# A change to a kernel

A Trainium2 kernel in raw Bass. Each change is traced through the code before it is run; then its result is given, and at the end why.

## The inputs

From the reference program:

~~~python
kernel_name = 'mk_gnn_resnorm_d4_gnn_r64_679e37'
~~~

The reference program's inputs, by name, type and shape:

~~~text
x: float32 [20000, 256]
src: int32 [5000]
dst: int32 [5000]
edge_attr_64: float32 [5000, 64]
L0_gnn_Wq: float32 [256, 256]
L0_gnn_bq: float32 [256]
L0_gnn_Wk: float32 [256, 256]
L0_gnn_bk: float32 [256]
L0_gnn_Wv: float32 [256, 256]
L0_gnn_bv: float32 [256]
L0_gnn_Wskip: float32 [256, 256]
L0_gnn_bskip: float32 [256]
L0_gnn_gamma: float32 [256]
L0_gnn_beta_ln: float32 [256]
L1_gnn_W: float32 [256, 256]
L1_gnn_W_e: float32 [64, 256]
L1_gnn_att_src: float32 [8, 32]
L1_gnn_att_dst: float32 [8, 32]
L1_gnn_att_edge: float32 [8, 32]
L1_gnn_bias: float32 [256]
L1_gnn_gamma: float32 [256]
L1_gnn_beta: float32 [256]
L2_gnn_W_in: float32 [256, 256]
L2_gnn_b_in: float32 [256]
L2_gnn_W_agg: float32 [3, 256, 256]
L2_gnn_W_self: float32 [3, 256, 256]
L2_gnn_b_hid: float32 [3, 256]
L2_gnn_W_out: float32 [256, 256]
L2_gnn_b_out: float32 [256]
L3_gnn_W1: float32 [256, 512]
L3_gnn_b1: float32 [512]
L3_gnn_W2: float32 [512, 512]
L3_gnn_b2: float32 [512]
L3_gnn_W3: float32 [512, 256]
L3_gnn_b3: float32 [256]
~~~

## The kernel

This version passes the check below. Parts that the changes do not touch are left out, as marked.

~~~python
from contextlib import ExitStack
import concourse.bass as bass
from concourse import mybir
F32 = mybir.dt.float32
I32 = mybir.dt.int32
U32 = mybir.dt.uint32
BF16 = mybir.dt.bfloat16
ALU = mybir.AluOpType
ACT = mybir.ActivationFunctionType
AX = mybir.AxisListType
P = 128
R = 125
J = 4
C = R * J
D = 256
DB = D // P
EPS = 1e-5
BIG = 1e30
def rows_of(table, n):
    return table[bass.ds(n * C, C), :].rearrange("(j p) d -> p j d", p=R)
def wide(row, j=J):
    return row.unsqueeze(1).broadcast_to([row.shape[0], j, row.shape[1]])
def wait(e, s, value):
    e.wait_ge(s, value)
    e.nop(nofuse=True)
def transposes(e, K, out, rows, blocks, width=P):
    for k in range(blocks):
        for j in range(J):
            last = e.transpose(out[0:width, k, j * R:(j + 1) * R],
                               rows[:, j, k * width:(k + 1) * width], K["ident"][0:R, 0:R])
    return last
def product_T(e, out, w, m, xT, blocks, first=True, last=True):
    for k in range(blocks):
        mm = e.matmul(out, w[:, k, m * P:(m + 1) * P], xT[:, k, :],
                      start=first and k == 0, stop=last and k == blocks - 1)
    return mm
def product_rows(e, out, w, xT, blocks, aggT=None, ident=None):
    for j in range(J):
        if aggT is None:
            for k in range(blocks):
                mm = e.matmul(out[0:R, j, :], xT[:, k, j * R:(j + 1) * R], w[:, k, :],
                              start=k == 0, stop=k == blocks - 1)
        else:
            for m in range(DB):
                half = out[0:R, j, m * P:(m + 1) * P]
                for k in range(blocks):
                    e.matmul(half, xT[:, k, j * R:(j + 1) * R], w[:, k, m * P:(m + 1) * P],
                             start=k == 0, stop=False)
                mm = e.matmul(half, aggT[:, m, j * R:(j + 1) * R], ident[:, :], start=False, stop=True)
    return mm
def agg_rows(e, out, aggT, ident):
    for j in range(J):
        for k in range(DB):
            mm = e.transpose(out[0:R, j, k * P:(k + 1) * P], aggT[:, k, j * R:(j + 1) * R], ident[:, :])
    return mm
# ... lines 56 to 83 left out
def ln_pool(e, K, L, t):
    wait(e, L["s_var"], t)
    e.tensor_scalar(L["vare"][:, :], L["mv"][:, :, 1], EPS, None, ALU.add).then_inc(L["s_vare"], 1)
    e.wait_ge(L["s_vare"], t)
    e.tensor_tensor(L["rstd"][:, :], L["vare"][:, :], K["mhalf"][:, :], ALU.pow).then_inc(L["s_rstd"], 1)
# ... lines 89 to 125 left out
        K[n] = sb(n, [P, m.shape[0] // P, m.shape[1]])
    for n, m in cols.items():
        K[n] = sb(n, [P, m.shape[0] // P])
    for n, m in rows.items():
        K[n] = sb(n, [R, m.shape[0]])
    K["ident"] = sb("ident", [P, P])
# ... lines 132 to 153 left out
def dense(nc, K, A, N, riding):
    chunks = N // C
    RING = 2
    with ExitStack() as ctx:
        sb, ps, sem = scopes(nc, ctx, "dense")
        xr, xb, u, v = (sb(n, [R, J, D]) for n in ("xr", "xb", "u", "v"))
        x1, x2, x3, xres = (sb(n, [R, J, D]) for n in ("x1", "x2", "x3", "xres"))
        t3, o, z = (sb(n, [R, J, D]) for n in ("t3", "o", "z"))
        xT, x2T, x3T = (sb(n, [P, DB, C]) for n in ("xT", "x2T", "x3T"))
# ... lines 163 to 173 left out
        s_x2, s_x2T, s_x2Tc = sem("s_x2"), sem("s_x2T"), sem("s_x2Tc")
# ... lines 175 to 177 left out
        s_z, s_za, s_zr, s_zb, s_out, s_st = (sem(n) for n in ("s_z", "s_za", "s_zr", "s_zb", "s_out", "s_st"))
# ... lines 179 to 227 left out
        def pe_group(e, c, part, g):
# ... lines 229 to 231 left out
            first = g > 0 and groups[g - 1][1] is not xin
# ... lines 233 to 342 left out
        def _(e):
            def front_0(c):
# ... lines 345 to 352 left out
                ln_vector(e, K, LF, 4 * c + 2, u, x1).then_inc(s_x1, 1)
            def front_1(c):
# ... lines 355 to 362 left out
                ln_scale(e, LF, 4 * c + 4, u, x2).then_inc(s_x2, 1)
            def back_1(c):
# ... lines 365 to 372 left out
                ln_scale(e, LB, c + 1, t3, x3).then_inc(s_x3, 1)
# ... lines 374 to 406 left out
        def _(e):
            e.sem_inc(s_st, 1)
            def front_0(c):
# ... lines 410 to 415 left out
                e.tensor_tensor(v[:, :, :], x1[:, :, :], wide(K["bias1"][:, :]), ALU.add).then_inc(s_y, 1)
                e.tensor_tensor(xb[:, :, :], x1[:, :, :], wide(K["beta1"][:, :]), ALU.add).then_inc(s_xb1, 1)
            def front_1(c):
                ln_pool(e, K, LF, 4 * c + 3)
                ln_pool(e, K, LF, 4 * c + 4)
                wait(e, s_x2, c + 1)
                if not isinstance(c, int) or c > 0:
                    wait(e, s_x3, c)
                e.tensor_tensor(t3[:, :, :], x2[:, :, :], wide(K["b_out"][:, :]), ALU.add).then_inc(s_tb, 1)
# ... lines 425 to 442 left out
TILES = 40
# ... lines 444 to 453 left out
def prepare(nc, K, A, S):
    E, N = K["E"], K["N"]
# ... lines 456 to 459 left out
    def stages(ctx):
        sb, ps, sem = scopes(nc, ctx, "prep")
        keyI = sb("keyI", [R, E], I32)
        first = sb("first", [R, E + 1])
# ... lines 464 to 475 left out
        pos, atF, half = sb("pos", [R, TILES]), sb("atF", [R, TILES]), sb("half", [R, TILES])
# ... lines 477 to 540 left out
        def scatter_edges(i, width, points):
            def at_point(e, t, part):
# ... lines 543 to 549 left out
                e.tensor_copy(payE[:, 0:width, :], pay[:, bass.ds(g * width, width), :]).then_inc(s_cE, 1)
# ... lines 551 to 586 left out
        def turn_rows(e, t, part):
            if part == 0:
                e.wait_ge(s_cnt, 1)
                e.dma_start(S["seg"], first[0:2, :]).then_inc(s_line, 16)
# ... lines 591 to 613 left out
        def scatter_nodes(i):
            def at_point(e, t, part):
# ... lines 616 to 621 left out
                e.tensor_copy(payB[:], payN[i][:, bass.ds(g * W, W), :]).then_inc(s_cN, 1)
# ... lines 623 to 630 left out
        def look_up(q):
            idx, name = looks[q]
            def at_point(e, t, part):
                g = t * POINTS + part
                use = g + q * (TILES // W)
                e.tensor_copy(idxE[:], idx[:, bass.ds(g * W, W)]).then_inc(s_cG, 1)
# ... lines 637 to 642 left out
                e.tensor_copy(info[name][:, bass.ds(g * W, W), :], gotB[:]).then_inc(s_copied, 1)
# ... lines 644 to 691 left out
        def degrees(e, t, part):
            if part == 0:
                e.wait_ge(s_pw, 1)
                e.tensor_tensor(dinv[0][:], deg[0][:], half[:], ALU.pow)
                e.tensor_tensor(dinv[1][:], deg[1][:], half[:], ALU.pow).then_inc(s_pd, 1)
# ... lines 697 to 751 left out
LANES = 2
def pipeline(e, base, pairs, load, rest, head=None):
    load(base)
    with e.Fori(base, base + pairs - 1) as i:
        if head:
            head(i)
        load(i + 1)
        rest(i)
    if head:
        head(base + pairs - 1)
    rest(base + pairs - 1)
# ... lines 763 to 771 left out
def before(e, s, i):
    if not isinstance(i, int) or i > 0:
        wait(e, s, i)
def gather(e, table, idx, idxb, buf, n, s_idx, t, s_row):
    e.tensor_copy(idxb[:], idx[:, bass.ds(n * J, J)]).then_inc(s_idx, 1)
    wait(e, s_idx, t)
    for j in range(J):
        e.indirect_dma_start(buf[:, j, :], None, table, bass.IndirectOffsetOnAxis(ap=idxb[:, j:j + 1], axis=0))\
            .then_inc(s_row, 16)
# ... lines 781 to 789 left out
def value_chunk(S, n):
    return S["V"][bass.ds(n, 1)].rearrange("o p k c -> p (o k) c")
def lane_scopes(nc, ctx, name):
    sb, ps, sem = scopes(nc, ctx, name)
    lanes = range(LANES)
# ... lines 795 to 797 left out
def scores0(nc, K, A, S, alpha):
    with ExitStack() as ctx:
        sb, ps, sem, _, _ = lane_scopes(nc, ctx, "sc0")
        ms, ow = sb("ms", [R, J, D]), sb("ow", [R, J, D])
        idxm, idxo = sb("idxm", [R, J], U32), sb("idxo", [R, J], U32)
        msT, owT, qT, vT, prod = (sb(n, [P, DB, C]) for n in ("msT", "owT", "qT", "vT", "prod"))
        pA, pB = ps("pA", [P, DB, 512]), ps("pB", [P, DB, 512])
        s_im, s_io, s_rm, s_ro, s_T, s_Tc, s_q, s_qc, s_k, s_v, s_pr, s_vc, s_al, s_alc, s_st = (
            sem(n) for n in ("s_im", "s_io", "s_rm", "s_ro", "s_T", "s_Tc", "s_q", "s_qc", "s_k", "s_v",
                             "s_pr", "s_vc", "s_al", "s_alc", "s_st"))
        block = ctx.enter_context(nc.Block())
        pairs = K["E"] // C // LANES
        lanes = range(LANES)
        @block.sync
        def _(e):
            with e.Fori(0, pairs) as i:
                for u in lanes:
                    wait(e, s_vc[u], i + 1)
                    e.dma_start(value_chunk(S, i * LANES + u), vT[u][:]).then_inc(s_st[u], 16)
# ... lines 817 to 819 left out
        def _(e):
            for u in lanes:
                e.sem_inc(s_st[u], 1)
            def load(i):
                for u in lanes:
                    before(e, s_T[u], i)
                    n = i * LANES + u
                    gather(e, A["x"], K["srcU"][0], idxm[u], ms[u], n, s_im[u], i + 1, s_rm[u])
                    gather(e, A["x"], K["dstU"][0], idxo[u], ow[u], n, s_io[u], i + 1, s_ro[u])
            pipeline(e, 0, pairs, load, lambda i: None)
        @block.tensor
        def _(e):
            for u in lanes:
                e.sem_inc(s_alc[u], 1)
            with e.Fori(0, pairs) as i:
                for u in lanes:
# ... lines 836 to 839 left out
                    transposes(e, K, pB[u], ow[u], DB).then_inc(s_T[u], 1)
                for u in lanes:
                    e.wait_ge(s_Tc[u], i + 1)
# ... lines 843 to 848 left out
                for u in lanes:
# ... lines 850 to 852 left out
                    mm.then_inc(s_v[u], 1)
# ... lines 854 to 861 left out
        def _(e):
            with e.Fori(0, pairs) as i:
                for u in lanes:
                    e.wait_ge(s_T[u], i + 1)
                    e.activation(msT[u][:], pA[u][:, :, 0:C], ACT.Copy)
                    e.activation(owT[u][:], pB[u][:, :, 0:C], ACT.Copy).then_inc(s_Tc[u], 1)
# ... lines 868 to 872 left out
                for u in lanes:
                    e.wait_ge(s_v[u], i + 1)
# ... lines 875 to 893 left out
def scores1(nc, K, A, S, alpha, adst):
    with ExitStack() as ctx:
# ... lines 896 to 898 left out
        msT, owT, vT = (sb(n, [P, DB, C]) for n in ("msT", "owT", "vT"))
        eaT = sb("eaT", [64, C])
        pA, pB = ps("pA", [P, DB, 512]), ps("pB", [P, DB, 512])
        s_im, s_ie, s_rm, s_re, s_lin, s_T, s_Tc, s_To, s_Toc, s_al, s_v, s_vc, s_alc, s_st = (
            sem(n) for n in ("s_im", "s_ie", "s_rm", "s_re", "s_lin", "s_T", "s_Tc", "s_To", "s_Toc", "s_al",
                             "s_v", "s_vc", "s_alc", "s_st"))
        block = ctx.enter_context(nc.Block())
        pairs = K["E"] // C // LANES
        lanes = range(LANES)
        @block.sync
        def _(e):
            def load(i):
                for u in lanes:
                    before(e, s_To[u], i)
                    e.dma_start(ow[u][:], rows_of(S["X1"], i * LANES + u)).then_inc(s_lin[u], 16)
            def store(i):
                for u in lanes:
                    wait(e, s_vc[u], i + 1)
                    e.dma_start(value_chunk(S, i * LANES + u), vT[u][:]).then_inc(s_st[u], 16)
# ... lines 918 to 921 left out
        def _(e):
            for u in lanes:
                e.sem_inc(s_st[u], 1)
            def load(i):
                for u in lanes:
                    before(e, s_T[u], i)
                    n = i * LANES + u
                    gather(e, S["X1"], K["m1s"], idxm[u], ms[u], n, s_im[u], i + 1, s_rm[u])
                    gather(e, A["edge_attr_64"], K["ordU"], idxe[u], ea[u], n, s_ie[u], i + 1, s_re[u])
            pipeline(e, 0, pairs, load, lambda i: None)
        @block.tensor
        def _(e):
            for u in lanes:
                e.sem_inc(s_alc[u], 1)
            with e.Fori(0, pairs) as i:
                for u in lanes:
# ... lines 938 to 941 left out
                    transposes(e, K, pB[u], ea[u], 1, 64).then_inc(s_T[u], 1)
                for u in lanes:
                    e.wait_ge(s_lin[u], i * 16 + 16)
                    e.wait_ge(s_Tc[u], i + 1)
# ... lines 946 to 948 left out
                    mm.then_inc(s_v[u], 1)
# ... lines 950 to 960 left out
        def _(e):
            with e.Fori(0, pairs) as i:
                for u in lanes:
                    e.wait_ge(s_T[u], i + 1)
                    e.activation(msT[u][:], pA[u][:, :, 0:C], ACT.Copy)
                    e.activation(eaT[u][:], pB[u][0:64, 0, 0:C], ACT.Copy).then_inc(s_Tc[u], 1)
# ... lines 967 to 969 left out
                for u in lanes:
                    e.wait_ge(s_v[u], i + 1)
                    e.wait_ge(s_st[u], i * 16 + 1)
                    e.activation(vT[u][:], pA[u][:, :, 0:C], ACT.Copy).then_inc(s_vc[u], 1)
# ... lines 974 to 981 left out
def softmax(nc, K, name, H, seg, alpha, adst):
    E = K["E"]
# ... lines 984 to 988 left out
        al, fr, mm, sg = alpha[0:H, :], far[0:H, :], m[0:H, :], seg[0:H, :]
# ... lines 990 to 1025 left out
def layer0_rows(nc, K, A, S, seg, attn):
    with ExitStack() as ctx:
        sb, ps, sem, sb1, sem1 = lane_scopes(nc, ctx, "l0")
        ow, xb, y, v, x1 = (sb(n, [R, J, D]) for n in ("ow", "xb", "y", "v", "x1"))
        idxb = sb("idxb", [R, J], U32)
        owT, vT, agg = (sb(n, [P, DB, C]) for n in ("owT", "vT", "agg"))
        carry = sb1("carry", [P, DB])
        pT, pE = ps("pT", [P, DB, 512]), ps("pE", [P, DB, 512])
        pR = [p[:, :, :].rearrange("p a (b d) -> p (a b) d", d=D) for p in pE]
        L = [ln_buffers(lambda n, s, u=u: sb1(f"{n}{u}", s), lambda n, u=u: sem1(f"{n}{u}"), "l0")
             for u in range(LANES)]
        s_idx, s_row, s_lin, s_T, s_Tc, s_ex, s_ag, s_r, s_u, s_g, s_xb, s_t, s_x1, s_st = (
            sem(n) for n in ("s_idx", "s_row", "s_lin", "s_T", "s_Tc", "s_ex", "s_ag", "s_r", "s_u",
                             "s_g", "s_xb", "s_t", "s_x1", "s_st"))
        block = ctx.enter_context(nc.Block())
        pairs = K["E"] // C // LANES
        lanes = range(LANES)
        parts = ((0, True), (pairs, False))
        @block.sync
        def _(e):
            def store(i):
                for u in lanes:
                    wait(e, s_x1[u], i + 1)
                    e.dma_start(rows_of(S["X1"], i * LANES + u), x1[u][:]).then_inc(s_st[u], 16)
            def load(i):
                for u in lanes:
                    before(e, s_ag[u], i)
                    e.dma_start(vT[u][:], value_chunk(S, i * LANES + u)).then_inc(s_lin[u], 16)
            for base, msg in parts:
                pipeline(e, base, pairs, load if msg else (lambda i: None), store)
# ... lines 1056 to 1058 left out
        def _(e):
            for u in lanes:
                e.sem_inc(s_st[u], 1)
            for base, msg in parts:
                def load(i):
                    for u in lanes:
                        before(e, s_T[u], i)
                        before(e, s_xb[u], i)
                        gather(e, A["x"], K["dstU"][0] if msg else K["srcU"][1], idxb[u], ow[u],
                               (i - base) * LANES + u, s_idx[u], i + 1, s_row[u])
                def head(i):
                    for u in lanes:
                        wait(e, s_row[u], i * (16 * J) + 16 * J)
                        e.tensor_tensor(xb[u][:], ow[u][:], wide(K["beta0"][:, :]), ALU.add).then_inc(s_xb[u], 1)
                def rest(i):
                    for half in (1, 2):
                        for u in lanes:
                            ln_pool(e, K, L[u], 2 * i + half)
                pipeline(e, base, pairs, load, rest, head)
        @block.tensor
        def _(e):
            for base, msg in parts:
                with e.Fori(base, base + pairs) as i:
                    for u in lanes:
                        wait(e, s_u[u], i + 1)
                        if msg:
                            for m in range(DB):
                                mm = e.matmul(pE[u][:, m, 0:C], K["rep0"][:, m * P:(m + 1) * P],
                                              attn[0:4, bass.ds((i * LANES + u) * C, C)], start=True, stop=True)
                            mm.then_inc(s_ex[u], 1)
                        e.wait_ge(s_row[u], i * (16 * J) + 16 * J)
                        transposes(e, K, pT[u], ow[u], DB).then_inc(s_T[u], 1)
                    for u in lanes:
                        if msg:
                            e.wait_ge(s_ag[u], i + 1)
                        e.wait_ge(s_Tc[u], i + 1)
                        product_rows(e, pR[u], K["Wskip"], owT[u], DB, agg[u] if msg else None, K["ident"])\
                            .then_inc(s_r[u], 1)
        @block.scalar
        def _(e):
            with e.Fori(0, 2 * pairs) as i:
                for u in lanes:
                    e.wait_ge(s_T[u], i + 1)
                    e.activation(owT[u][:], pT[u][:, :, 0:C], ACT.Copy).then_inc(s_Tc[u], 1)
# ... lines 1103 to 1106 left out
        def _(e):
# ... lines 1108 to 1110 left out
            for base, msg in parts:
                def sums(i):
                    e.drain()
                    for u in lanes:
                        wait(e, s_ex[u], i + 1)
                        e.wait_ge(s_lin[u], i * 16 + 16)
                        e.tensor_tensor(vT[u][:], vT[u][:], pE[u][:, :, 0:C], ALU.mult)
                        e.drain()
                        edge_scan(e, seg, i * LANES + u, vT[u], agg[u], carry, DB).then_inc(s_ag[u], 1)
                        e.drain()
                def rest(i, ahead):
                    e.drain()
                    for u in lanes:
                        e.wait_ge(s_r[u], i + 1)
                        e.tensor_tensor(y[u][:], pR[u][0:R, :, :], wide(K["bskip"][:, :]), ALU.add)\
                            .then_inc(s_u[u], 1)
                    for u in lanes:
                        e.wait_ge(s_g[u], i + 1)
                        ln_stats(e, L[u], 2 * i + 1, v[u])
                    ahead()
                    for u in lanes:
                        wait(e, s_xb[u], i + 1)
                        ln_affine(e, L[u], 2 * i + 1, v[u], K["gamma0"], xb[u], y[u]).then_inc(s_t[u], 1)
                    for u in lanes:
                        e.wait_ge(s_t[u], i + 1)
                        ln_stats(e, L[u], 2 * i + 2, y[u])
                    for u in lanes:
                        wait(e, s_st[u], i * 16 + 1)
                        ln_scale(e, L[u], 2 * i + 2, y[u], x1[u]).then_inc(s_x1[u], 1)
                with_next(e, base, pairs, msg, sums, rest)
def layer1_rows(nc, K, A, S, seg, attn):
    with ExitStack() as ctx:
        sb, ps, sem, sb1, sem1 = lane_scopes(nc, ctx, "l1")
        x1, xb, y, v, x2, h = (sb(n, [R, J, D]) for n in ("x1", "xb", "y", "v", "x2", "h"))
        b_in = sb1("b_in", [R, D])
        x2T, vT, agg = (sb(n, [P, DB, C]) for n in ("x2T", "vT", "agg"))
        carry = sb1("carry", [P, DB])
        pT = ps("pT", [P, DB, 512])
        pA = [p[:, :, :].rearrange("p a (b d) -> p (a b) d", d=D) for p in pT]
        pR = ps("pR", [P, J, D])
        L = [ln_buffers(lambda n, s, u=u: sb1(f"{n}{u}", s), lambda n, u=u: sem1(f"{n}{u}"), "l1")
             for u in range(LANES)]
        s_b = sem1("s_b")
        s_lin, s_v, s_ex, s_ag, s_r, s_y, s_xb, s_ya, s_t, s_x2, s_T, s_Tc, s_h, s_hc, s_st, s_sth = (
            sem(n) for n in ("s_lin", "s_v", "s_ex", "s_ag", "s_r", "s_y", "s_xb", "s_ya", "s_t", "s_x2",
                             "s_T", "s_Tc", "s_h", "s_hc", "s_st", "s_sth"))
# ... lines 1157 to 1182 stand in the diff
        @block.gpsimd
        def _(e):
# ... lines 1185 to 1221 stand in the diff
                for u in lanes:
                    e.wait_ge(s_T[u], i + 1)
                    e.activation(x2T[u][:], pT[u][:, :, 0:C], ACT.Copy).then_inc(s_Tc[u], 1)
        @block.vector
        def _(e):
            e.memset(carry[:], 0.0)
            for u in lanes:
                e.sem_inc(s_hc[u], 1)
            e.wait_ge(s_b, 16)
            def hidden(i):
                for u in lanes:
                    wait(e, s_sth[u], i * 16 + 1)
                    e.wait_ge(s_h[u], i + 1)
                    e.tensor_tensor(h[u][:], pR[u][0:R, :, :], wide(b_in[:, :]), ALU.add).then_inc(s_hc[u], 1)
            for base, count, msg in ((0, 1, True), (1, pairs - 1, True), (pairs, 1, False),
                                     (pairs + 1, pairs - 1, False)):
                with e.Fori(base, base + count) as i:
                    e.drain()
                    if msg:
                        for u in lanes:
                            wait(e, s_ex[u], i + 1)
                            e.wait_ge(s_v[u], i * 16 + 16)
                            e.tensor_tensor(vT[u][:], vT[u][:], pT[u][:, :, 0:C], ALU.mult)
                            e.drain()
                            edge_scan(e, seg, i * LANES + u, vT[u], agg[u], carry, DB).then_inc(s_ag[u], 1)
                            e.drain()
                        for u in lanes:
                            wait(e, s_r[u], i + 1)
                            e.wait_ge(s_y[u], i + 1)
                            e.tensor_tensor(y[u][:], y[u][:], pA[u][0:R, :, :], ALU.add)
                        e.drain()
                    for u in lanes:
                        wait(e, s_y[u], i + 1)
                        ln_stats(e, L[u], 2 * i + 1, y[u])
                    if count > 1:
                        hidden(i - 1)
                    for u in lanes:
                        wait(e, s_xb[u], i + 1)
                        ln_affine(e, L[u], 2 * i + 1, y[u], K["gamma1"], xb[u], v[u]).then_inc(s_t[u], 1)
                    for u in lanes:
                        e.wait_ge(s_t[u], i + 1)
                        ln_stats(e, L[u], 2 * i + 2, v[u])
                    for u in lanes:
                        wait(e, s_st[u], i * 16 + 1)
                        ln_scale(e, L[u], 2 * i + 2, v[u], x2[u]).then_inc(s_x2[u], 1)
                if count > 1:
                    hidden(base + count - 1)
def layer2_rows(nc, K, A, S, seg, l):
    tail = l == 2
    with ExitStack() as ctx:
        sb, ps, sem, sb1, sem1 = lane_scopes(nc, ctx, f"l2{l}")
        ow, ms, h, x2, y, x3 = (sb(n, [R, J, D]) for n in ("ow", "ms", "h", "x2", "y", "x3"))
        bias = sb1("bias", [R, D])
        idxm, idxo = sb("idxm", [R, J], U32), sb("idxo", [R, J], U32)
        owT, agg, hT = (sb(n, [P, DB, C]) for n in ("owT", "agg", "hT"))
        carry = sb1("carry", [P, DB])
        pT, pM = ps("pT", [P, DB, 512]), ps("pM", [P, DB, 512])
        pR = [p[:, :, :].rearrange("p a (b d) -> p (a b) d", d=D) for p in pM]
        L = [ln_buffers(lambda n, s, u=u: sb1(f"{n}{u}", s), lambda n, u=u: sem1(f"{n}{u}"), "l2")
             for u in range(LANES)]
        s_b = sem1("s_b")
        s_im, s_io, s_own, s_ownG, s_x2, s_x2G, s_msg, s_w, s_T, s_M, s_Tc, s_ag, s_r = (
            sem(n) for n in ("s_im", "s_io", "s_own", "s_ownG", "s_x2", "s_x2G", "s_msg", "s_w", "s_T", "s_M",
                             "s_Tc", "s_ag", "s_r"))
        s_b1, s_h, s_hTc, s_o, s_ob, s_x3, s_st = (
            sem(n) for n in ("s_b1", "s_h", "s_hTc", "s_o", "s_ob", "s_x3", "s_st"))
        block = ctx.enter_context(nc.Block())
        pairs = K["E"] // C // LANES
        lanes = range(LANES)
        parts = ((0, False), (pairs, True))
# ... lines 1292 to 1300 left out
        def _(e):
            e.dma_start(bias[:], A["L2_gnn_b_hid"][l].unsqueeze(0).broadcast_to([R, D])).then_inc(s_b, 16)
            for base, msg in parts:
                def load(i):
                    for u in lanes:
                        n = i * LANES + u
                        if not (msg and l == 0):
                            before(e, s_T[u], i)
                            e.dma_start(ow[u][:], rows_of(S["H"][l], n)).then_inc(s_own[u], 16)
                        if tail and not msg:
                            wait(e, s_ob[u], i + 1)
                            e.dma_start(x2[u][:], rows_of(S["X2"], n)).then_inc(s_x2[u], 16)
                def store(i):
                    for u in lanes:
                        n = i * LANES + u
                        if tail:
                            wait(e, s_x3[u], i + 1)
                            e.dma_start(rows_of(S["X3"], n), x3[u][:]).then_inc(s_st[u], 16)
                        else:
                            wait(e, s_h[u], i + 1)
                            e.dma_start(rows_of(S["H"][l + 1], n), h[u][:]).then_inc(s_st[u], 16)
                pipeline(e, base, pairs, load, store)
# ... lines 1323 to 1325 left out
        def _(e):
            for u in lanes:
                e.sem_inc(s_st[u], 1)
            for base, msg in parts:
                def load(i):
                    for u in lanes:
                        if not msg:
                            continue
                        n = (i - base) * LANES + u
                        before(e, s_M[u], i - base)
                        gather(e, S["H"][l], K["m1d"] if l == 0 else K["m2d"], idxm[u], ms[u], n, s_im[u],
                               i - base + 1, s_msg[u])
                        if l == 0:
                            before(e, s_T[u], i)
                            gather(e, S["H"][l], K["ownB"], idxo[u], ow[u], n, s_io[u], i - base + 1, s_ownG[u])
                        if tail:
                            wait(e, s_ob[u], i + 1)
                            gather(e, S["X2"], K["ownB"], idxo[u], x2[u], n, s_io[u], i - base + 1, s_x2G[u])
                def head(i):
                    if tail:
                        for u in lanes:
                            there(e, i, msg, s_x2[u], s_x2G[u])
                            e.tensor_tensor(x2[u][:], x2[u][:], wide(K["b_out"][:, :]), ALU.add)\
                                .then_inc(s_x2b[u], 1)
                def rest(i):
                    if tail:
                        for u in lanes:
                            ln_pool(e, K, L[u], i + 1)
                pipeline(e, base, pairs, load, rest, head)
        @block.tensor
        def _(e):
            for base, msg in parts:
                with e.Fori(base, base + pairs) as i:
                    for u in lanes:
                        there(e, i, msg and l == 0, s_own[u], s_ownG[u])
                        transposes(e, K, pT[u], ow[u], DB).then_inc(s_T[u], 1)
# ... lines 1362 to 1366 left out
                    for u in lanes:
                        if msg:
                            wait(e, s_ag[u], i - base + 1)
                        else:
                            wait(e, s_free[u], i + 1)
                        e.wait_ge(s_Tc[u], i + 1)
                        if tail:
                            for m in range(DB):
                                mm = product_T(e, pM[u][:, m, 0:C], Wself, m, owT[u], DB, last=not msg)
                                if msg:
                                    mm = product_T(e, pM[u][:, m, 0:C], Wagg, m, agg[u], DB, first=False)
                            mm.then_inc(s_r[u], 1)
                            continue
                        terms = [(owT[u], Wself)] + ([(agg[u], Wagg)] if msg else [])
                        for j in range(J):
                            for a, (xT, w) in enumerate(terms):
                                for k in range(DB):
                                    mm = e.matmul(pR[u][0:R, j, :], xT[:, k, j * R:(j + 1) * R], w[:, k, :],
                                                  start=a == 0 and k == 0,
                                                  stop=a == len(terms) - 1 and k == DB - 1)
                        mm.then_inc(s_r[u], 1)
                    if tail:
                        for u in lanes:
                            e.wait_ge(s_hTc[u], i + 1)
                            product_rows(e, pR[u], K["W_out"], hT[u], DB).then_inc(s_o[u], 1)
        @block.scalar
        def _(e):
            with e.Fori(0, 2 * pairs) as i:
                for u in lanes:
                    e.wait_ge(s_T[u], i + 1)
                    e.activation(owT[u][:], pT[u][:, :, 0:C], ACT.Copy).then_inc(s_Tc[u], 1)
                for u in lanes:
                    if tail:
                        e.wait_ge(s_r[u], i + 1)
# ... lines 1401 to 1404 left out
                    else:
                        e.wait_ge(s_st[u], i * 16 + 1)
                        e.wait_ge(s_b1[u], i + 2)
                        e.activation(h[u][:], y[u][:], ACT.Relu).then_inc(s_h[u], 1)
        @block.vector
        def _(e):
# ... lines 1411 to 1415 left out
            for base, msg in parts:
                def sums(i):
# ... lines 1418 to 1421 left out
                    for u in lanes:
                        wait(e, s_M[u], i - base + 1)
                        edge_scan(e, seg, (i - base) * LANES + u, pM[u], agg[u], carry, DB)\
                            .then_inc(s_ag[u], 1)
                        e.drain()
                def rest(i, ahead):
                    e.drain()
                    if not tail:
                        for u in lanes:
                            wait(e, s_r[u], i + 1)
                            e.tensor_tensor(y[u][:], pR[u][0:R, :, :], wide(bias[:, :]), ALU.add)\
                                .then_inc(s_b1[u], 1)
                    if tail:
                        for u in lanes:
                            wait(e, s_x2b[u], i + 1)
                            wait(e, s_o[u], i + 1)
                            e.tensor_tensor(y[u][:], pR[u][0:R, :, :], x2[u][:], ALU.add).then_inc(s_ob[u], 1)
# ... lines 1439 to 1442 left out
                        for u in lanes:
                            wait(e, s_st[u], i * 16 + 1)
                            ln_scale(e, L[u], i + 1, y[u], x3[u]).then_inc(s_x3[u], 1)
                    else:
                        for u in lanes:
                            wait(e, s_h[u], i + 1)
                        ahead()
                with_next(e, base, pairs, msg, sums, rest)
def layer3_rows(nc, K, A, S, seg, l):
    with ExitStack() as ctx:
# ... lines 1453 to 1459 left out
        x3 = sb("x3", [R, J, D]) if l == 2 else None
        bias = sb1("bias", [R, w_out])
        idxm, idxo, idxr = (sb(n, [R, J], U32) for n in ("idxm", "idxo", "idxr"))
        agg, tT = sb("agg", [P, nb, C]), sb("tT", [P, nb, C])
# ... lines 1464 to 1467 left out
        L = [ln_buffers(lambda n, s, u=u: sb1(f"{n}{u}", s), lambda n, u=u: sem1(f"{n}{u}"), "l3")
             for u in range(LANES)]
        s_b = sem1("s_b")
        s_im, s_io, s_ir, s_own, s_ownG, s_x3, s_x3G, s_msg, s_wo, s_wm, s_M, s_To, s_ag, s_tT = (
            sem(n) for n in ("s_im", "s_io", "s_ir", "s_own", "s_ownG", "s_x3", "s_x3G", "s_msg", "s_wo",
                             "s_wm", "s_M", "s_To", "s_ag", "s_tT"))
        s_r, s_b1, s_g, s_gT, s_z, s_zc, s_xa, s_st, s_sc, s_out = (
            sem(n) for n in ("s_r", "s_b1", "s_g", "s_gT", "s_z", "s_zc", "s_xa", "s_st", "s_sc",
                             "s_out"))
        block = ctx.enter_context(nc.Block())
        pairs = K["E"] // C // LANES
        lanes = range(LANES)
        parts = ((0, True), (pairs, False))
        src = [S["X3"], S["G"], S["Z"]][l]
# ... lines 1482 to 1492 left out
        def _(e):
            e.dma_start(bias[:], vec.unsqueeze(0).broadcast_to([R, w_out])).then_inc(s_b, 16)
            for base, msg in parts:
                def load(i):
                    for u in lanes:
                        n = i * LANES + u
                        if not (msg and l == 0):
                            if l == 2:
                                before(e, s_b1[u], i + 1)
                            else:
                                before(e, s_To[u], i)
                            e.dma_start(ow[u][:], rows_of(src, n)).then_inc(s_own[u], 16)
                        if l == 2 and not msg:
                            before(e, s_xa[u], i)
                            e.dma_start(x3[u][:], rows_of(S["X3"], n)).then_inc(s_x3[u], 16)
                def store(i):
                    for u in lanes:
                        n = i * LANES + u
                        if l == 0:
                            wait(e, s_g[u], i + 1)
                            e.dma_start(rows_of(S["G"], n), y[u][:]).then_inc(s_st[u], 16)
                        if l == 1:
                            wait(e, s_zc[u], i + 2)
                            e.dma_start(rows_of(S["Z"], n), z[u][:]).then_inc(s_st[u], 16)
                pipeline(e, base, pairs, load, store)
            for u in lanes:
                if l < 2:
                    e.wait_ge(s_st[u], 32 * pairs + 1)
                else:
                    e.wait_ge(s_sc[u], 2 * pairs * G)
        @block.gpsimd
        def _(e):
            for u in lanes:
                e.sem_inc(s_st[u], 1)
            for base, msg in parts:
                def load(i):
                    for u in lanes:
                        if not msg:
                            continue
                        n = i * LANES + u
                        before(e, s_M[u], i)
                        gather(e, src, K["m2s"] if l == 0 else K["m1s"], idxm[u], ms[u], n, s_im[u], i + 1,
                               s_msg[u])
# ... lines 1536 to 1544 stand in the diff
                    for u in lanes:
                        col = K["outA"] if msg else K["outB"]
                        e.tensor_copy(idxr[u][:], col[:, bass.ds(((i - base) * LANES + u) * J, J)])\
                            .then_inc(s_ir[u], 1)
                        ln_pool(e, K, L[u], i + 1)
                    for u in lanes:
                        wait(e, s_ir[u], i + 1)
                        wait(e, s_out[u], i + 1)
                        for j in range(J):
                            e.indirect_dma_start(A["out"],
                                                 bass.IndirectOffsetOnAxis(ap=idxr[u][:, j:j + 1], axis=0),
                                                 z[u][:, j, :], None, bounds_check=K["N"] - 1, oob_is_err=False)\
# ... lines 1557 to 1563 stand in the diff
                with e.Fori(base, base + pairs) as i:
                    if msg:
                        for u in lanes:
                            wait(e, s_free[u], i + 1)
                            wait(e, s_wm[u], i + 1)
                            transposes(e, K, pQ[u], ms[u], nb).then_inc(s_M[u], 1)
                    if l == 2:
                        if msg:
                            for u in lanes:
                                wait(e, s_ag[u], i + 1)
                                agg_rows(e, pZ[u], agg[u], K["ident"]).then_inc(s_r[u], 1)
                    else:
                        for u in lanes:
                            if msg:
                                wait(e, s_ag[u], i + 1)
                                wait(e, s_wo[u], i + 1)
                            else:
                                wait(e, s_free[u], i + 1)
                                own_there(e, i, u, msg)
                            transposes(e, K, pQ[u], ow[u], nb).then_inc(s_To[u], 1)
                        w = K["W1"] if l == 0 else K["W2"]
                        for u in lanes:
                            e.wait_ge(s_tT[u], i + 1)
                            if l == 1:
                                for m in range(2 * DB):
                                    mm = product_T(e, pQ[u][:, m, 0:C], w, m, tT[u], nb)
                                mm.then_inc(s_r[u], 1)
                                continue
                            for j in range(J):
                                for k in range(nb):
                                    mm = e.matmul(pQ[u][0:R, j, :], tT[u][:, k, j * R:(j + 1) * R], w[:, k, :],
                                                  start=k == 0, stop=k == nb - 1)
                            mm.then_inc(s_r[u], 1)
                    if l == 1:
                        for u in lanes:
                            e.wait_ge(s_gT[u], i + 1)
                            product_rows(e, pZ[u], K["W3"], gT[u], 2 * DB).then_inc(s_z[u], 1)
        @block.scalar
        def _(e):
            with e.Fori(0, 2 * pairs) as i:
                for u in lanes:
                    if l == 1:
                        e.wait_ge(s_r[u], i + 1)
# ... lines 1607 to 1613 left out
        def _(e):
# ... lines 1615 to 1619 left out
            for base, msg in parts:
                def sums(i):
# ... lines 1622 to 1627 left out
                    for u in lanes:
                        wait(e, s_M[u], i + 1)
                        edge_scan(e, seg, i * LANES + u, pQ[u], agg[u], carry, nb).then_inc(s_ag[u], 1)
                        e.drain()
                def rest(i, ahead):
                    e.drain()
                    if l < 2:
                        for u in lanes:
                            wait(e, s_To[u], i + 1)
                            if msg:
                                e.tensor_tensor(tT[u][:], pQ[u][:, 0:nb, 0:C], agg[u][:], ALU.add)\
# ... lines 1639 to 1641 left out
                        for u in lanes:
# ... lines 1643 to 1645 left out
                            wait(e, s_r[u], i + 1)
# ... lines 1647 to 1655 left out
                    else:
                        for u in lanes:
                            if msg:
                                wait(e, s_r[u], i + 1)
# ... lines 1660 to 1664 left out
                        for u in lanes:
                            wait(e, s_g[u], i + 1)
                            there(e, i, msg, s_x3[u], s_x3G[u], pairs)
                            e.tensor_tensor(y[u][:], y[u][:], x3[u][:], ALU.add).then_inc(s_xa[u], 1)
# ... lines 1669 to 1674 left out
                with_next(e, base, pairs, msg, sums, rest)
def build(nc, A):
    K = {}
    N, _ = A["x"].shape
    E = A["src"].shape[0]
# ... lines 1680 to 1682 left out
    S = dict(
# ... lines 1684 to 1687 left out
        X1=scratch("X1", [2 * E, D]), X2=scratch("X2", [2 * E, D]), X3=scratch("X3", [2 * E, D]),
        H=[scratch(f"H{i}", [2 * E, D]) for i in range(3)],
        G=scratch("G", [2 * E, 2 * D]), Z=scratch("Z", [2 * E, D]))
    with ExitStack() as ctx:
# ... lines 1692 to 1696 left out
        for n in ("ordU", "m1s", "m2s", "m1d", "m2d", "ownA", "ownB", "outA", "outB"):
# ... lines 1698 to 1701 left out
        K["rep0"], K["rep1"], K["sum0"] = K["sb"]("rep0", [4, D]), K["sb"]("rep1", [8, D]), K["sb"]("sum0", [P, DB, 4])
# ... lines 1703 to 1705 left out
        with ExitStack() as c2:
            sb = scopes(nc, c2, "attn")[0]
# ... lines 1708 to 1749 left out
~~~

## The check

Each version is built for the chip and then run in the instruction-level simulator with its race detector on. The run must end, and the outputs must be finite and agree with the reference within bounds. A version can fail by a data race, a semaphore race, a deadlock, NaN or inf, wrong values, a read of memory that it has not written, or a refusal by the build. The simulator fills memory that was never written with NaN and refuses most reads of bytes that still belong to an earlier tile.

## Change 1, to the kernel above

~~~diff
--- before.py
+++ after.py
@@ -1157,26 +1157,29 @@
         block = ctx.enter_context(nc.Block())
         pairs = K["E"] // C // LANES
         lanes = range(LANES)
-        parts = ((0, True), (pairs, False))
         @block.sync
         def _(e):
             e.dma_start(b_in[:], A["L2_gnn_b_in"].unsqueeze(0).broadcast_to([R, D])).then_inc(s_b, 16)
-            for base, msg in parts:
-                def load(i):
-                    for u in lanes:
-                        before(e, s_xb[u], i)
-                        e.dma_start(x1[u][:], rows_of(S["X1"], i * LANES + u)).then_inc(s_lin[u], 16)
-                        if msg:
-                            before(e, s_ag[u], i)
-                            e.dma_start(vT[u][:], value_chunk(S, i * LANES + u)).then_inc(s_v[u], 16)
-                def store(i):
-                    for u in lanes:
-                        wait(e, s_x2[u], i + 1)
-                        e.dma_start(rows_of(S["X2"], i * LANES + u), x2[u][:]).then_inc(s_st[u], 16)
-                    for u in lanes:
-                        wait(e, s_hc[u], i + 2)
-                        e.dma_start(rows_of(S["H"][0], i * LANES + u), h[u][:]).then_inc(s_sth[u], 16)
-                pipeline(e, base, pairs, load, store)
+            def load(i, msg):
+                for u in lanes:
+                    before(e, s_xb[u], i)
+                    e.dma_start(x1[u][:], rows_of(S["X1"], i * LANES + u)).then_inc(s_lin[u], 16)
+                    if msg:
+                        before(e, s_ag[u], i)
+                        e.dma_start(vT[u][:], value_chunk(S, i * LANES + u)).then_inc(s_v[u], 16)
+            def store(i):
+                for u in lanes:
+                    wait(e, s_x2[u], i + 1)
+                    e.dma_start(rows_of(S["X2"], i * LANES + u), x2[u][:]).then_inc(s_st[u], 16)
+                for u in lanes:
+                    wait(e, s_hc[u], i + 2)
+                    e.dma_start(rows_of(S["H"][0], i * LANES + u), h[u][:]).then_inc(s_sth[u], 16)
+            load(0, True)
+            for first, count, msg in ((0, pairs - 1, True), (pairs - 1, 1, False), (pairs, pairs - 1, False)):
+                with e.Fori(first, first + count) as i:
+                    load(i + 1, msg)
+                    store(i)
+            store(2 * pairs - 1)
             for u in lanes:
                 e.wait_ge(s_st[u], 32 * pairs + 1)
                 e.wait_ge(s_sth[u], 32 * pairs + 1)
@@ -1185,37 +1188,57 @@
             for u in lanes:
                 e.sem_inc(s_st[u], 1)
                 e.sem_inc(s_sth[u], 1)
-            with e.Fori(0, 2 * pairs) as i:
-                e.drain()
-                for u in lanes:
+            def with_bias(i):
+                for u in lanes:
+                    before(e, s_t[u], i)
                     wait(e, s_lin[u], i * 16 + 16)
                     e.tensor_tensor(y[u][:], x1[u][:], wide(K["bias1"][:, :]), ALU.add).then_inc(s_y[u], 1)
+            def with_beta(i):
                 for u in lanes:
                     e.tensor_tensor(xb[u][:], x1[u][:], wide(K["beta1"][:, :]), ALU.add).then_inc(s_xb[u], 1)
-                for half in (1, 2):
-                    for u in lanes:
-                        ln_pool(e, K, L[u], 2 * i + half)
+            def pair(i, more):
+                for u in lanes:
+                    ln_pool(e, K, L[u], 2 * i + 1)
+                if more:
+                    with_bias(i + 1)
+                for u in lanes:
+                    ln_pool(e, K, L[u], 2 * i + 2)
+                if more:
+                    with_beta(i + 1)
+            with_bias(0)
+            with_beta(0)
+            with e.Fori(0, 2 * pairs - 1) as i:
+                pair(i, True)
+            pair(2 * pairs - 1, False)
         @block.tensor
         def _(e):
-            for base, msg in parts:
-                with e.Fori(base, base + pairs) as i:
-                    for u in lanes:
-                        if msg:
-                            for m in range(DB):
-                                mm = e.matmul(pT[u][:, m, 0:C], K["rep1"][:, m * P:(m + 1) * P],
-                                              attn[0:8, bass.ds((i * LANES + u) * C, C)], start=True, stop=True)
-                            mm.then_inc(s_ex[u], 1)
-                    if msg:
-                        for u in lanes:
-                            wait(e, s_ag[u], i + 1)
-                            agg_rows(e, pA[u], agg[u], K["ident"]).then_inc(s_r[u], 1)
-                    for u in lanes:
-                        e.wait_ge(s_x2[u], i + 1)
-                        transposes(e, K, pT[u], x2[u], DB).then_inc(s_T[u], 1)
-                    for u in lanes:
-                        wait(e, s_hc[u], i + 1)
-                        e.wait_ge(s_Tc[u], i + 1)
-                        product_rows(e, pR[u], K["W_in"], x2T[u], DB).then_inc(s_h[u], 1)
+            def expand(i):
+                for u in lanes:
+                    before(e, s_Tc[u], i)
+                    for m in range(DB):
+                        mm = e.matmul(pT[u][:, m, 0:C], K["rep1"][:, m * P:(m + 1) * P],
+                                      attn[0:8, bass.ds((i * LANES + u) * C, C)], start=True, stop=True)
+                    mm.then_inc(s_ex[u], 1)
+            def pair(i, msg, more):
+                if msg:
+                    for u in lanes:
+                        wait(e, s_ag[u], i + 1)
+                        agg_rows(e, pA[u], agg[u], K["ident"]).then_inc(s_r[u], 1)
+                for u in lanes:
+                    e.wait_ge(s_x2[u], i + 1)
+                    transposes(e, K, pT[u], x2[u], DB).then_inc(s_T[u], 1)
+                if more:
+                    expand(i + 1)
+                for u in lanes:
+                    wait(e, s_hc[u], i + 1)
+                    e.wait_ge(s_Tc[u], i + 1)
+                    product_rows(e, pR[u], K["W_in"], x2T[u], DB).then_inc(s_h[u], 1)
+            expand(0)
+            with e.Fori(0, pairs - 1) as i:
+                pair(i, True, True)
+            pair(pairs - 1, True, False)
+            with e.Fori(pairs, 2 * pairs) as i:
+                pair(i, False, False)
         @block.scalar
         def _(e):
             with e.Fori(0, 2 * pairs) as i:
@@ -1536,9 +1559,11 @@
                         if l == 0:
                             before(e, s_To[u], i)
                             gather(e, src, K["ownA"], idxo[u], ow[u], n, s_io[u], i + 1, s_ownG[u])
-                        if l == 2:
+                def head(i):
+                    for u in lanes:
+                        if l == 2 and msg:
                             before(e, s_xa[u], i)
-                            gather(e, S["X3"], K["ownA"], idxo[u], x3[u], n, s_io[u], i + 1, s_x3G[u])
+                            gather(e, S["X3"], K["ownA"], idxo[u], x3[u], i * LANES + u, s_io[u], i + 1, s_x3G[u])
                 def rest(i):
                     if l < 2:
                         return
@@ -1557,7 +1582,7 @@
                                 .then_inc(s_sc[u], 16)
                     for u in lanes:
                         wait(e, s_sc[u], i * G + G)
-                pipeline(e, base, pairs, load, rest)
+                pipeline(e, base, pairs, load, rest, head)
         @block.tensor
         def _(e):
             for base, msg in parts:
~~~

### Trace

1. Hunks in order.
   - layer1 sync: `parts` goes. `load(i, msg)` and `store(i)` run as `load(0, True)`, three `Fori` loops and a last store (x1, vT, x2, h; s_lin, s_v, s_st, s_sth).
   - layer1 gpsimd: the `e.drain()` goes. `with_bias(i + 1)` (writes y) moves between the two `ln_pool` calls of pair i, with a new wait on s_t. `with_beta(i + 1)` (writes xb) ends pair i.
   - layer1 tensor: `expand(i + 1)` (writes pT, increments s_ex) moves before `product_rows` of pair i, with a wait on s_Tc.
   - layer3 gpsimd, two hunks: the x3 gather (idxo, x3, s_io, s_x3G) moves from `load` into a `head`, which is passed to `pipeline`.

2. Sync trips, taking pairs = 5 as an example. `load(0)`; i = 0..3 gives load(1), store(0) up to load(4), store(3), all with vT. i = 4 gives load(5, False), store(4). i = 5..8 gives load(6..9, False), store(5..8). Then store(9). That is ten x1 loads, five vT loads and ten of each store, so the final waits `32 * pairs + 1` = 161 on s_st and s_sth match 1 + 10*16. The one new order is load(5) ahead of store(4).

3. Can load(i+1) overwrite x1 too soon? `before(e, s_xb[u], i)` with argument i+1 waits for s_xb >= i+1, the xb add of pair i. The y add of pair i reads the same x1[u] earlier on the Pool queue, and core k serves the same 16 partitions in both, so the later add's completion on all eight cores follows the earlier one's. vT waits for s_ag >= i+1, the scan of pair i. Each stream's earlier DMA was already awaited: s_lin by Pool before s_xb rose, s_v by Vector before s_ag rose. No two DMAs therefore fill one count together, which is the sharing the Trainium skill's page "DMA: Bandwidth & Descriptors" warns of.

4. y is the bold move. Pool, pair 0: `ln_pool` 1 on both lanes, then `with_bias(1)`, which writes y[u]. Vector still has work in pair 0; does any of it read y? After `ln_affine(e, L[u], 2 * i + 1, y[u], ..., v[u]).then_inc(s_t[u], 1)` come `ln_stats(..., v[u])` and `ln_scale(..., v[u], x2[u])`, which use v. The accumulation `y += pA` and the first `ln_stats` precede that affine. The helper's body is left out, but its increment is on the returned, last instruction of a FIFO engine. `before(e, s_t[u], 1)` needs pair 0's affine; in the loop the argument is an expression, so the wait is emitted. Middle trip i = 4: s_t >= 5, again pair 4. Closed by that wait, per lane, with a separate nop.

5. Does Vector read the new y for the right pair? s_y reaches i+2 once pair i+1's bias add lands. Pair i+1 waits for `s_y[u], i + 1` at its own index. Early increments cannot mislead pair i, which has already passed its s_y waits, since s_t came after them.

6. xb: `with_beta(i + 1)` carries no wait of its own. It follows `ln_pool` 2i+2 on both lanes, each starting with `wait(e, L["s_var"], t)`. Vector reaches `ln_stats(2i+2)` only after `e.wait_ge(s_t[u], i + 1)`, so pair i's read of xb[u] has completed. The x1 it reads was awaited on s_lin in `with_bias(i + 1)`. Closed.

7. The removed drain: what else did it separate? vare and rstd are the remaining Pool-written buffers. `ln_pool(2i+3)` overwrites vare after s_var reaches 2i+3; `ln_stats(2i+3)` comes after `ln_scale(2i+2)`, which uses the rstd of step 2i+2, which was computed from the old vare. The helper bodies that wait on s_rstd are left out, but the two halves inside a pair rest on the same chain. Within `ln_pool` the read after write is guarded by `e.wait_ge(L["s_vare"], t)`. No ordering is found that hung on the drain alone.

8. Pool against sync, for a cycle. In pair i, `with_bias(i+1)` needs s_lin for load(i+1). Sync reaches it after store(i-1), which needs `s_hc[u], i + 1`, that is hidden(i-1). Vector runs hidden(i-1) in pair i after `ln_stats(2i+1)` and before the affine, needing no Pool work of pair i. Its needs are s_h from product_rows(i-1) and s_sth from store(i-2), issued before load(i). load(i+1) then needs s_xb >= i+1 (done at the end of pair i-1, or by `with_beta(0)`) and s_ag >= i+1. The affine needs only rstd step 2i+1 and xb of pair i. No cycle.

9. The boundary, i = 4: Pool wants load(5) inside pair 4. Vector runs hidden(4) after its second loop, and that needs `ln_scale` of pair 4 and so Pool's `ln_pool` 10, behind `with_bias(5)`. If store(4) came before load(5), this would lock. Sync has `(pairs - 1, 1, False)`, whose body issues load(5) first. Closed. Last trip: `pair(2 * pairs - 1, False)` asks for no load(10).

10. pT is shared: pA is a view of it. Per lane the chain is expand(i), Vector's multiply, scan, s_ag, agg_rows(i), Vector's add to y, x2, transposes(i), the ScalarE copy, s_Tc, expand(i+1). `expand(i + 1)` waits for s_Tc >= i+1, the copy of pair i. agg_rows waits for s_ag, which follows the multiply's read of pT. transposes wait for s_x2, which follows the read of pA. Can expand(i+1) meet another engine in its bank? [P, 2, 512] fp32 takes two whole banks per lane, and the only lane-u reader still active, the copy, has been awaited. The PSUM page makes bank × quadrant the unit to guard, and every handover here has a semaphore.

11. Does the interposed expand disturb pR or the bits? pR lies in other banks; `start=True` in expand clears only its own pT bank. Each pT use begins afresh with a transpose or a start. product_rows(i) still waits for s_hc >= i+1 and s_Tc >= i+1. x2T is rewritten only after s_T(i+1), and the x2 behind it follows hidden(i-1), which waited for product_rows(i-1).

12. Counts: expand(0), then expand(1..4) in the `Fori(0, 4)`, none in pair 4: s_ex ends at 5, matching five message pairs. `pair(4, True, False)` leaves pT holding transposes, and non-message pair 5 overwrites it after product_rows(4) waited for s_Tc >= 5. `attn` is indexed with (i+1)*LANES+u, at most chunk 9 of 0..9, in bounds.

13. layer3, l == 2, message part: the order becomes head(i), load(i+1), rest(i). `head(0)` inside the loop waits for s_xa >= 0, which holds at once. head(i) for i > 0 waits for s_xa >= i; Vector had awaited s_x3G before that add, so both x3 and the idxo read by the old gather are free. s_io is counted i+1, n is i*LANES+u, and the last call takes int 4. The count of gathers is unchanged at five per lane.

14. Could head wait on something behind it? s_xa of pair i-1 precedes the normalisation and the scatter which rest(i-1) already awaited through s_out and s_sc. Vector's pair i needs x3(i), issued by head(i) before rest(i). `load(i+1)` waits for s_M as it did, now without the x3 wait. Non-message pairs take x3 from sync, so `if l == 2 and msg` matches the old `continue`. The Vector lines between (1647 to 1655, 1660 to 1664, 1669 to 1674) are left out; nothing printed makes load(i+1) depend on rest(i).

15. Weighing: no printed access is unordered and no wait cycle was found. The riskiest new access is Pool's early write of y[u] while Vector finishes pair i; `before(e, s_t[u], i)` inside `with_bias` closes it. Next is expand into pT, closed by `before(e, s_Tc[u], i)`. The boundary load of pair 5 is placed to avoid the lock. The forecast is that the version passes, with the residual doubt in the unprinted helper bodies.

Verdict before the run: it passes the check (chance of passing: 88 in 100).

### Result

The version passed the check.

## Why change 1 passed

A near version deadlocked:

~~~text
DeadlockException: Deadlock detected!
simulate(): machine quiescent with 43 timeline(s) still parked — deadlock:
  core 0 I-12248: parked on SemWait { wait: SyncWait { sync_type: semaphore, id: 127, ant_name: Some("l1_s_x20"), wait_mode: sem_ge_imm, wait_value: Some(5), wait_reg: None }, receive_overhead_ns: 0 }
  core 0 I-12384: parked on SemWait { wait: SyncWait { sync_type: semaphore, id: 109, ant_name: Some("l1_s_lin0"), wait_mode: sem_ge_reg, wait_value: None, wait_reg: Some("Pool_tmp_12381") }, receive_overhead_ns: 8 }
[cut]
~~~

From that version to this one:

~~~diff
--- before.py
+++ after.py
@@ -1158,24 +1158,27 @@
         pairs = K["E"] // C // LANES
         lanes = range(LANES)
-        parts = ((0, True), (pairs, False))
         @block.sync
         def _(e):
             e.dma_start(b_in[:], A["L2_gnn_b_in"].unsqueeze(0).broadcast_to([R, D])).then_inc(s_b, 16)
-            for base, msg in parts:
-                def load(i):
-                    for u in lanes:
-                        before(e, s_xb[u], i)
-                        e.dma_start(x1[u][:], rows_of(S["X1"], i * LANES + u)).then_inc(s_lin[u], 16)
-                        if msg:
-                            before(e, s_ag[u], i)
-                            e.dma_start(vT[u][:], value_chunk(S, i * LANES + u)).then_inc(s_v[u], 16)
-                def store(i):
-                    for u in lanes:
-                        wait(e, s_x2[u], i + 1)
-                        e.dma_start(rows_of(S["X2"], i * LANES + u), x2[u][:]).then_inc(s_st[u], 16)
-                    for u in lanes:
-                        wait(e, s_hc[u], i + 2)
-                        e.dma_start(rows_of(S["H"][0], i * LANES + u), h[u][:]).then_inc(s_sth[u], 16)
-                pipeline(e, base, pairs, load, store)
+            def load(i, msg):
+                for u in lanes:
+                    before(e, s_xb[u], i)
+                    e.dma_start(x1[u][:], rows_of(S["X1"], i * LANES + u)).then_inc(s_lin[u], 16)
+                    if msg:
+                        before(e, s_ag[u], i)
+                        e.dma_start(vT[u][:], value_chunk(S, i * LANES + u)).then_inc(s_v[u], 16)
+            def store(i):
+                for u in lanes:
+                    wait(e, s_x2[u], i + 1)
+                    e.dma_start(rows_of(S["X2"], i * LANES + u), x2[u][:]).then_inc(s_st[u], 16)
+                for u in lanes:
+                    wait(e, s_hc[u], i + 2)
+                    e.dma_start(rows_of(S["H"][0], i * LANES + u), h[u][:]).then_inc(s_sth[u], 16)
+            load(0, True)
+            for first, count, msg in ((0, pairs - 1, True), (pairs - 1, 1, False), (pairs, pairs - 1, False)):
+                with e.Fori(first, first + count) as i:
+                    load(i + 1, msg)
+                    store(i)
+            store(2 * pairs - 1)
             for u in lanes:
                 e.wait_ge(s_st[u], 32 * pairs + 1)
~~~

At the seam between message and non-message pairs, the version could most easily have locked. Pool's `pair(i, True)` calls `with_bias(i + 1)` before `ln_pool(e, K, L[u], 2 * i + 2)`, so finishing pair i needs the x1 load of pair i+1. With pairs = 5, pair 4 needs load(5). The loop entry `(pairs - 1, 1, False)` issues that load before store(4), whose x2 wait needs pair 4's second normalisation.

The near version kept `pipeline(e, base, pairs, load, store)` per part. The first pipeline ends with store(4), and only then does the second begin with load(5). The message fits this. One instruction waits for `l1_s_x20` to reach 5, the value of `wait(e, s_x2[u], i + 1)` in store(4). Another waits on `l1_s_lin0` through `Pool_tmp_12381`, as `with_bias(i + 1)` inside Pool's `Fori` does. The message does not name the first one's engine: likely sync, although TensorE's `e.wait_ge(s_x2[u], i + 1)` in pair 4 has the same value. The cycle is store(4), `ln_scale` of pair 4, `ln_pool` 10, `with_bias(5)`, load(5), store(4).

The rule comes from the code's queue order and is supported by the message.

On a chip. No chip run of this version is shown, and a pass in the simulator leaves that open.

The trace in hindsight. The forecast was right. Step 9 decided it: it named the seam, the lock that store(4) before load(5) would cause, and the line that avoids it; the near version's run confirms that lock.

Step 8 is false at the seam: "Vector runs hidden(i-1) in pair i after `ln_stats(2i+1)`" fails for i = 5, where `hidden(base + count - 1)` runs hidden(4) before pair 5. Step 9 has the right place.

Step 11 is true if its "s_T(i+1)" means the count i + 1, which the transposes of pair i reach. Read as pair i+1, its indices would each be one too low: that x2 follows hidden(i), which waited for product_rows(i).

Steps 7 and 14 rested partly on left-out lines. The pass settles the doubts about the removed drain and the moved gather for the simulator.

To carry over. When an engine's work for the next iteration is moved ahead of work that finishes the current one, check at each seam between loop parts that the queue feeding it issues the next load before the store that waits for the current result.
